# A change to a kernel

A Trainium2 kernel in raw Bass. Each change is traced through the code before it is run; then its result is given, and at the end why.

## The inputs

From the reference program:

~~~python
kernel_name = 'mk_decoder_postln_d1_seqx_r4_4f0264'
~~~

The reference program's inputs, by name, type and shape:

~~~text
x: float32 [1, 2048, 256]
ctx_1024: float32 [1, 1601, 256]
L0_attn_rotation_params: float32 [16, 16]
L0_attn_entangle_params: float32 [16, 16]
L0_xattn_Wq: float32 [256, 256]
L0_xattn_bq: float32 [256]
L0_xattn_Wk: float32 [256, 256]
L0_xattn_bk: float32 [256]
L0_xattn_Wv: float32 [256, 256]
L0_xattn_bv: float32 [256]
L0_xattn_Wo: float32 [256, 256]
L0_xattn_bo: float32 [256]
L0_ffn_weight_q: int8 [256, 256]
L0_ffn_weight_scale: float32 [256]
L0_ffn_bias: float32 [256]
~~~

## The kernel

This version passes the check below. Parts that the changes do not touch are left out, as marked.

~~~python
from contextlib import ExitStack
import math
import numpy as np
import concourse.bass as bass
from concourse import mybir
P = 128
F32 = mybir.dt.float32
F32R = mybir.dt.float32r
BF16 = mybir.dt.bfloat16
I8 = mybir.dt.int8
ALU = mybir.AluOpType
ACT = mybir.ActivationFunctionType
AX = mybir.AxisListType
L, D, H, DH = 2048, 256, 16, 16
NT = L // P
LC = 1601
NCT = (LC + P - 1) // P
CT = D // P
ROWS = 3 * DH
KROWS = ROWS + 2
GROUP = 64
RING = 3
BODY = 6
LOOPS = 2
UNITS = 16
AHEAD = 21
EX_RING = 3
FILL_USES = 2 * AHEAD + 1
BODY_USES = BODY * (2 * UNITS + 2)
CHUNK = 512
NF = 9
EPS = 1e-5
TOPK = int(2 * math.log(L))
NEG = -3.0e38
ROUND = 1.5 * 2.0 ** 23
C1, S1, R2 = math.cos(math.pi / 8), math.sin(math.pi / 8), math.sqrt(0.5)
K_PARTS = [(0, 0), (16, 1), (32, 0)]
Q_PARTS = [(0, 0), (16, 0), (32, 1)]
LOADS = 2 * (len(K_PARTS) + len(Q_PARTS))
LATE_LOADS = 8
# ... lines 41 to 64 left out
def decoder_layer(nc, A, out):
    ctx = ExitStack()
    base = (nc.sbuf_base + 31) // 32 * 32
    KB = 1024
    names = [0]
    def sb(off, shape, dt=F32):
        names[0] += 1
        return nc.alloc_sbuf_tensor_at(f"t{names[0]}", shape, dt, offset=base + off)
    O_X, O_Y, O_KV, O_KQ = 0, 16 * KB, 32 * KB, 64 * KB
    O_SP, O_P, O_OSB, O_V = 88 * KB, 120 * KB, 136 * KB, 140 * KB
    O_T1, O_T2, O_FR, O_S, O_RING = 146 * KB, 160 * KB, 170 * KB, 186 * KB, 191 * KB + 768
    class Region:
        def __init__(self, at, end):
            self.at, self.end = at, end
        def __call__(self, shape, dt=F32):
            size = int(np.prod(shape[1:])) * {F32: 4, F32R: 4, BF16: 2, I8: 1}[dt]
            t = sb(self.at, shape, dt)
            self.at += (size + 31) // 32 * 32
            assert self.at <= self.end, (self.at, self.end)
            return t
    xT = sb(O_Y, [P, CT, L])
    O_FULL, O_HIGH = (O_SP, O_FR), (O_SP + 16 * KB, O_P)
# ... lines 87 to 97 left out
    y_sb = x_sb
    k_ring = [sb(o, [P, L], F32R) for o in (O_KQ, O_KQ + 16 * KB, O_RING)]
    q_ring = [sb(o, [P, L], F32R) for o in (O_KQ + 8 * KB, O_Y, O_RING + 8 * KB)]
    probs = [sb(O_P + 2 * KB * n, [P, CHUNK]) for n in range(8)]
    o_sb = [sb(O_OSB + 2 * KB * n, [P, CHUNK]) for n in range(2)]
    v_ring = [sb(O_Y + 8 * KB + 2 * KB * b, [P, NT, 32]) for b in range(RING)]
    kv = sb(O_KV, [P, NT, 2 * D])
    kvy = sb(O_SP, [P, 16, 2 * D])
    tab_fwd = sb(O_T1, [P, NF, 3, P])
    tab_inv = sb(O_T2, [P, NF, 2, P])
    mid = Region(O_FR, O_FR + 16 * KB)
    attn = [sb(O_V + KB * b, [P, NT, DH]) for b in range(RING)]
    bo_b, ws_b, fb_b = mid([P, D]), mid([P, D]), mid([P, D])
    wffn_int8, wffn = mid([P, CT, D], I8), mid([P, CT, D], BF16)
# ... lines 112 to 132 left out
    csum, gvec, bb, extra = small([P, CT]), small([P, CT]), small([1, 1]), small([1, 1])
    assert base + O_RING + 16 * KB <= 229344
    x1 = sb(O_X, [P, NT, D])
    spec = sb(O_KV, [P, NF, 5, D])
# ... lines 137 to 139 left out
    junk = sb(O_OSB + 8 * KB, [P, 2, D])
    c_marked = [sb(O_X + 512 * n, [16, P]) for n in range(3)]
    cand, own, keep, bar, picked = (sb(O_X + 2 * KB + 64 * n, [16, 16]) for n in range(5))
    spread, all_marked, flags = (sb(O_X + (3 + n) * KB, [16, 16, 16]) for n in range(3))
    all_rest = sb(O_X + 6 * KB, [16, 16, 16])
    gtmp = sb(O_OSB, [P, 2, 2, P])
    c_big = sb(O_OSB, [P, 8, D])
    z = sb(O_SP, [P, NF, 2, D])
    zs_a, zs_b = sb(O_SP + 18 * KB, [P, 14, D]), sb(O_X, [P, 16, D])
    x2 = sb(O_Y, [P, NT, D])
    x2b = sb(O_KV, [P, NT, D])
    TILE_OF = [0, 8] + [t for n in range(1, 8) for t in (n, 16 - n)]
    GROUPS = 4
    xq = sb(O_KV + 16 * KB, [P, 4, D])
    xqc = sb(O_KV + 20 * KB, [P, 4, D])
    xqb = sb(O_KV + 24 * KB, [P, NT, D], BF16)
    xqT = sb(O_KV + 32 * KB, [P, NT, D], BF16)
    y3 = sb(O_SP, [P, NT, D])
    x3 = sb(O_X, [P, NT, D])
    ps = ctx.enter_context(nc.psum_tensor("ps", [P, 8, CHUNK], F32))
    mx_ps = [ps[:, 0:2, :], ps[:, 2:4, :]]
    def ex_bank(e):
        return ps[:, 4 + e % EX_RING, :]
    o_ps = ps[:, 7, :]
    out_t = [t[:, 0, 0:NT * 17].rearrange("p (s c d) -> p s c d", s=4, d=17) for t in mx_ps]
    mt_ps = [t[:, 0, 0:P] for t in mx_ps]
    ks = nc.dram_tensor("k_parts", [2, D, L], F32, kind="Internal").ap()
    qs = nc.dram_tensor("q_parts", [2, D, L], F32, kind="Internal").ap()
    sems = {}
    def S(name):
        if name not in sems:
            sems[name] = ctx.enter_context(nc.semaphore(name))
        return sems[name]
    HALF = L // 2
    PIECES = [(0, 0, slice(0, HALF)), (1, 0, slice(0, HALF)), (0, 0, slice(HALF, L)), (1, 0, slice(HALF, L)),
              (0, 1, slice(0, L)), (1, 1, slice(0, L))]
    CTX_BANKS = (4, 5, 7)
    V_BANK = (1, 2, 3, 0, 1, 2, 5, 6, 3)
    kq_loaded = [S(f"kq_loaded{b}") for b in range(RING)]
    m_rows = [S(f"m_rows{b}") for b in range(RING)]
    parts_out = [S(f"parts_out{c}") for c in range(CT)]
    SLOT_R = {0: 0, 8: 1, 4: 2, 2: 4, 6: 5, 1: 8, 7: 9, 3: 10, 5: 11}
    SLOT_I = {4: 3, 2: 6, 6: 7, 1: 12, 7: 13, 3: 14, 5: 15}
    X_ORDER = [0, 8, 4, 1, 7, 3, 5, 2, 6]
    F_ORDER = [0, 8, 4, 2, 6, 1, 7, 3, 5]
    slot = [zs_a[:, n, :] for n in range(14)] + [zs_b[:, n, :] for n in range(16)]
    F1, F2, G1, G3, SA1, SA2, SB1, SB2 = slot[22:30]
    O = {4: c_big[:, 4, :], 1: y1[:, 4, :], 2: y1[:, 5, :], 3: y1[:, 6, :], 5: y1[:, 7, :], 6: y1[:, 8, :], 7: y1[:, 9, :]}
    SD = c_big[:, 5, :]
    block = ctx.enter_context(nc.Block())
    def load(sp, b, h):
        for r in (0, GROUP):
            for o, m in K_PARTS:
                sp.dma_start(k_ring[b][r + o:r + o + DH, :].bitcast(F32), ks[m, bass.ds(h * DH, DH), :])\
                  .then_inc(kq_loaded[b], 16)
            for o, m in Q_PARTS:
                sp.dma_start(q_ring[b][r + o:r + o + DH, :].bitcast(F32), qs[m, bass.ds(h * DH, DH), :])\
                  .then_inc(kq_loaded[b], 16)
    def mT_uses(it, hb, left=None):
        before = hb * UNITS + 11
        if left is not None:
            before = min(before, left - AHEAD - 1)
        return FILL_USES + 2 + it * BODY_USES + 2 * before + 2 * hb + 1
    def rows(sp, b, uses):
        sp.wait_ge(S("mx_free"), uses + 2)
        for r in (0, GROUP):
            sp.dma_start(q_ring[b][r + ROWS:r + KROWS, :].bitcast(F32).rearrange("p (t i) -> p t i", i=P), mT[:, :])\
              .then_inc(m_rows[b], 16)
    @block.sync
    def _(sp):
# ... lines 210 to 216 left out
        def send_first(ring, parts, m, tile):
            for r in (0, GROUP):
                for o, part in parts:
                    if part == m:
                        sp.dma_start(ring[0][r + o:r + o + DH, :].bitcast(F32), tile[0:DH, :]).then_inc(S("first_loaded"), 16)
# ... lines 222 to 224 left out
        sp.wait_ge(S("k_ones_first"), 1)
        send_first(k_ring, K_PARTS, 0, high[0][1])
        sp.wait_ge(S("low_ready"), 3)
        send_first(q_ring, Q_PARTS, 1, full[0][0])
        sp.wait_ge(S("low_ready"), 4)
        send_first(k_ring, K_PARTS, 1, full[0][1])
        def send_parts(c):
            for m, tiles in enumerate((high[c], full[c])):
                sp.dma_start(qs[m, c * P:(c + 1) * P, :], tiles[0][:, :]).then_inc(parts_out[c], 16)
                sp.dma_start(ks[m, c * P:(c + 1) * P, :], tiles[1][:, :]).then_inc(parts_out[c], 16)
# ... lines 235 to 244 left out
        sp.wait_ge(parts_out[1], 64)
        late = [(block_ones, "tab_block"), (bo_b, "bo_b"), (ws_b, "ws_b"), (fb_b, "fb_b"), (sign, "tab_sign"), (w16, "tab_w16"), (e16, "tab_e16")]
        for t, name in late:
            sp.dma_start(t[:, :], A[name]).then_inc(S("late_in"), 16)
        sp.dma_start(wffn_int8[:, :, :], A["wffnT_bytes"].bitcast(I8).rearrange("(c p) n -> p c n", p=P))\
          .then_inc(S("late_in"), 16)
        assert len(late) + 1 == LATE_LOADS
        sp.wait_ge(S("kv_ps"), NCT)
        sp.wait_ge(S("csum_ready"), CT)
        sp.dma_start(tab_fwd[:, :, :, :], A["tab_fwd"]).then_inc(S("tabs_in"), 16)
        sp.dma_start(tab_inv[:, :, :, :], A["tab_inv"]).then_inc(S("tabs_in"), 16)
        def step(it, hb, more_rows, more_loads, left=None):
            h = it * BODY + hb
            if more_rows:
                rows(sp, (hb + 1) % RING, mT_uses(it, hb, left))
            if more_loads:
                sp.wait_ge(S("quads_done"), (h + 1) * UNITS + 2)
                load(sp, hb % RING, h + RING)
        with sp.Fori(0, LOOPS) as it:
            for hb in range(BODY):
                step(it, hb, True, True)
        for hb in range(H - LOOPS * BODY):
            h = LOOPS * BODY + hb
            step(LOOPS, hb, h + 1 < H, h + RING < H, (H - LOOPS * BODY) * UNITS)
        o_v = out.rearrange("(n p) c -> p n c", p=P)
        stores = 0
        for k in range(GROUPS):
# ... lines 272 to 275 left out
            while tiles:
                n = 2 if len(tiles) > 1 and tiles[1] == tiles[0] + 1 else 1
                r = slice(tiles[0], tiles[0] + n)
                sp.dma_start(o_v[:, r, :], x3[:, r, :]).then_inc(S("stored"), 16)
# ... lines 280 to 282 left out
    def _(pe):
# ... lines 284 to 286 left out
        for e in range(CT):
            for half, (wl, wr) in enumerate(((wkT, wqT), (wvT, wo))):
                for c in range(CT):
                    pe.matmul(ps[:, 4 + e, half * D:(half + 1) * D], wl[:, c, e * P:(e + 1) * P], wr[:, c, :],
                              start=(c == 0), stop=(c == CT - 1))
        for half, (bl, wr) in enumerate(((bkc, wqT), (bvc, wo))):
            for c in range(CT):
                pe.matmul(ps[0:1, 7, half * D:(half + 1) * D], bl[:, c:c + 1], wr[:, c, :],
                          start=(c == 0), stop=(c == CT - 1))
        for e in range(CT):
# ... lines 297 to 302 left out
        def context(n):
            t, half, c = n // 4, n // 2 % 2, n % 2
            if n == 0:
                pe.wait_ge(S("ctx_in"), 16)
                pe.wait_ge(S("ones_set"), 1)
                pe.wait_ge(S("fold_sb"), 5)
                pe.matmul(ps[:, 6, :], ones_row[0:1, :], bias_row[0:1, :], start=True, stop=True)\
                  .then_inc(S("fold_ps"), 1)
            if n % 4 == 0 and t >= 3:
                pe.wait_ge(S("kv_sb"), t - 2)
            m = min(P, LC - t * P)
            last = pe.matmul(ps[0:m, CTX_BANKS[t % 3], half * D:(half + 1) * D], ctxT[:, c, t * P:t * P + m],
                             ab[:, c, half * D:(half + 1) * D], start=(c == 0), stop=(c == CT - 1))
            if n % 4 == 3:
                last.then_inc(S("kv_ps"), 1)
        def maxima(b, half, tile, use, slot):
            pe.wait_ge(S("mx_free"), use + 1)
            for n in range(2):
                k0, r = half * 1024 + n * CHUNK, slice(n * GROUP, n * GROUP + ROWS)
                last = pe.matmul(mx_ps[slot][:, n, :], q_ring[b][r, tile * P:(tile + 1) * P],
                                 k_ring[b][r, k0:k0 + CHUNK], start=True, stop=True)
            last.then_inc(S("mx_ready"), 1)
        def turn_maxima(h, use, slot):
            pe.wait_ge(S("split_ready"), h + 1)
            pe.wait_ge(S("mx_free"), use + 1)
            pe.transpose(mt_ps[slot], msplit[:, :, :].rearrange("p m t -> p (m t)"), ident[:, :])\
              .then_inc(S("mx_ready"), 1)
        def scores(it, n, c):
            hb, j = n // UNITS, n % UNITS
            e = it * (BODY * UNITS * 4) + 4 * n + c
            b = hb % RING
            if j == 0 and c == 0:
                pe.wait_ge(m_rows[b], (it * (BODY // RING) + hb // RING) * 32 + 32)
            pe.wait_ge(S("probs_ready"), e + 1)
            r = slice(c % 2 * GROUP, c % 2 * GROUP + KROWS)
            pe.matmul(ex_bank(4 * n + c), k_ring[b][r, j * P:(j + 1) * P],
                      q_ring[b][r, c * CHUNK:(c + 1) * CHUNK], start=True, stop=True).then_inc(S("scores_ready"), 1)
        def values(it, n):
            hb, j = n // UNITS, n % UNITS
            if j == 0:
                pe.wait_ge(S("o_copied"), it * BODY + hb + 1)
                pe.wait_ge(S("v_ready"), it * BODY + hb + 1)
            pe.wait_ge(S("probs_ready"), (it * (BODY * UNITS) + n) * 4 + 4 + EX_RING)
            for c in range(4):
                last = pe.matmul(o_ps[32 * c:32 * c + 32, :], v_ring[hb % RING][:, j, :],
                                 probs[4 * (n % 2) + c][:, :], start=(j == 0), stop=(j == UNITS - 1))
            last.then_inc(S("quads_done"), 1)
        def turn_out(h, bank, use, slot):
            pe.wait_ge(S("o_copied"), h + 2)
            pe.wait_ge(S("mx_free"), use + 1)
            for s in range(4):
                last = pe.matmul(out_t[slot][:, s, :, :], o_sb[bank][:, s * P:(s + 1) * P], sel[:, :],
                                 start=True, stop=True)
            last.then_inc(S("mx_ready"), 1)
        done, FIRST = 0, 4
        use = 0
        for step in range(2 * AHEAD):
            g, half = step // 2, step % 2
            if step == 0:
                pe.wait_ge(S("first_loaded"), 16 * 12)
            if g == UNITS and half == 0:
                pe.wait_ge(kq_loaded[1], 16 * LOADS)
            if g == UNITS + 1 and half == 0:
                pe.wait_ge(S("consts_in"), 32)
                turn_maxima(0, use, use % 2)
                use += 1
            maxima(g // UNITS, half, g % UNITS, use, use % 2)
            use += 1
            while step >= FIRST and done < 4 * NCT and done * (2 * UNITS + 2 - FIRST) < (step + 1 - FIRST) * 4 * NCT:
                context(done)
                done += 1
        pe.wait_ge(S("fold_sb"), 6)
        pe.wait_ge(S("kv_sb"), NCT)
        pe.wait_ge(S("v_set"), RING)
        pe.wait_ge(S("k_ones"), 2)
        def stretch(it, first, last, use, end=None):
            more = lambda n: end is None or n < end
            for n in range(first, last + 1):
                hb, j = n // UNITS, n % UNITS
                h, g, at = it * BODY + hb, n + AHEAD, it * BODY_USES
                mb = g // UNITS % RING
                values(it, n)
                if more(n + 1):
                    scores(it, n + 1, 3)
                if j == 0 and n:
                    turn_out(h - 1, (hb + 1) % 2, at + use, use % 2)
                    use += 1
                if j == 12 and more(n + UNITS):
                    turn_maxima(h + 1, at + use, use % 2)
                    use += 1
                if more(g):
                    if g % UNITS == 0:
                        nth = it * (BODY // RING) + g // UNITS // RING + (1 if mb else 0)
                        pe.wait_ge(kq_loaded[mb], nth * (16 * LOADS))
                    maxima(mb, 0, g % UNITS, at + use, use % 2)
                    use += 1
                if more(g):
                    maxima(mb, 1, g % UNITS, at + use, use % 2)
                    use += 1
                if more(n + 2):
                    for c in range(EX_RING):
                        scores(it, n + 2, c)
            return use
        for e in range(4 + EX_RING):
            scores(0, e // 4, e % 4)
        use = stretch(0, 0, 0, use)
        with pe.Fori(0, LOOPS) as it:
            stretch(it, 1, BODY * UNITS, use)
        left = (H - LOOPS * BODY) * UNITS
        use = stretch(LOOPS, 1, left - 1, use, left)
        turn_out(H - 1, (H - 1) % 2, LOOPS * BODY_USES + use, use % 2)
        all_uses = LOOPS * BODY_USES + use + 1
        def forward(src, cols, f, re, im):
            yr = src[:, SLOT_R[f], cols]
            odd = f not in (0, 8)
            pe.matmul(re, tab_fwd[:, f, 0, :], yr, start=True, stop=not odd)
            if odd:
                pe.matmul(re, tab_fwd[:, f, 2, :], src[:, SLOT_I[f], cols], start=False, stop=True)
            last = pe.matmul(im, tab_fwd[:, f, 1, :], yr, start=True, stop=not odd)
            if odd:
                last = pe.matmul(im, tab_fwd[:, f, 0, :], src[:, SLOT_I[f], cols], start=False, stop=True)
            return last
        pe.wait_ge(S("tabs_in"), 32)
        pe.wait_ge(S("kvy_ready"), 1)
        pe.wait_ge(S("mx_free"), all_uses + 2)
        pe.wait_ge(S("csum_ready"), CT)
        for c in range(CT):
            last = pe.matmul(ps[0:1, 3, 0:1], csum[:, c:c + 1], gvec[:, c:c + 1], start=(c == 0), stop=(c == CT - 1))
        last.then_inc(S("fold_ps"), 1)
        for n, f in enumerate(X_ORDER):
            if n == 3:
                pe.wait_ge(S("fold_sb"), 7)
            if n >= 4:
                pe.wait_ge(S("kf_sb"), n - 3)
            forward(kvy, slice(0, D), f, ps[:, n % 4, 0:D], ps[:, n % 4, D:2 * D]).then_inc(S("kf_ps"), 1)
        def values_dft(n, bank):
            f = F_ORDER[n]
            forward(kvy, slice(D, 2 * D), f, ps[:, bank, 0:D], ps[:, bank, D:2 * D]).then_inc(S("vf_ps"), 1)
        for n in range(4):
            pe.wait_ge(S("kf_sb"), 6 + n)
            values_dft(n, V_BANK[n])
        pe.wait_ge(S("probs_ready"), H * 64 + EX_RING)
        pe.wait_ge(S("attn_ready"), H + 1)
        for n, f in enumerate(X_ORDER):
# ... lines 447 to 465 left out
        o = ps[:, 0, 0:18].rearrange("p (f m) -> p f m", m=2)
        pe.matmul(o, tab_inv[:, 0, 0, :], rj[:, :, 0:2], start=True, stop=False)
        pe.matmul(o, tab_inv[:, 0, 1, :], rj[:, :, 2:4], start=False, stop=True).then_inc(S("u_ps"), 1)
        pe.wait_ge(S("u_sb"), 1)
        pe.transpose(ps[0:18, 1, 0:P], u_sb[:, :], ident[:, :]).then_inc(S("u_ps"), 1)
        pe.wait_ge(S("u_sb"), 2)
        pe.matmul(ps[0:16, 2, 0:P], w16[:, :], uT[:, :], start=True, stop=True).then_inc(S("corr_ps"), 1)
        values_dft(6, V_BANK[6])
        pe.wait_ge(S("cand_spread"), 1)
        pe.matmul(ps[0:16, 4, 0:2 * P], ones16[0:16, 0:16], spread[:, :, :].rearrange("p b j -> p (b j)"),
                  start=True, stop=True).then_inc(S("cand_all"), 1)
        values_dft(7, V_BANK[7])
        values_dft(8, V_BANK[8])
        pe.wait_ge(S("w_ready"), 1)
        pe.matmul(ps[:, 7, 0:1], ones16[0:16, :], wsum[0:16, :], start=True, stop=True).then_inc(S("wsum_ps"), 1)
        pe.matmul(ps[:, 0, 0:18], w_tiles[:, :], e16[:, :], start=True, stop=True).then_inc(S("h_ps"), 1)
        pe.wait_ge(S("h_sb"), 4)
        o = ps[:, 1, 0:18].rearrange("p (f m) -> p f m", m=2)
        pe.matmul(o, tab_fwd[:, 0, 0, :], hh[:, :, 0:2], start=True, stop=False)
        pe.matmul(o, tab_fwd[:, 0, 1, :], hh[:, :, 2:4], start=False, stop=True).then_inc(S("h_ps"), 1)
        pe.wait_ge(S("vf_sb"), 2 * NF)
        for n, f in enumerate(F_ORDER):
            pe.wait_ge(S("g_ready"), 2 * (n + 1))
            if n >= 6:
                pe.wait_ge(S("z_sb"), n - 5)
            w = D if f in (0, 8) else 2 * D
            o = ps[:, 2 + n % 6, 0:w]
            if f in (0, 8):
                pe.matmul(o, gtab[:, f, 0, :], spec[:, f, 2, :], start=True, stop=False)
                last = pe.matmul(o, gtab[:, f, 1, :], spec[:, f, 3, :], start=False, stop=True)
            else:
                pe.matmul(o, gtab[:, f, 0, :], spec[:, f, 2:4, :].rearrange("p a c -> p (a c)"), start=True, stop=False)
                last = pe.matmul(o, gtab[:, f, 1, :], spec[:, f, 3:5, :].rearrange("p a c -> p (a c)"),
                                 start=False, stop=True)
            last.then_inc(S("z_ps"), 1)
        pe.wait_ge(S("wffn_ready"), 1)
# ... lines 502 to 520 left out
    def _(act):
        act.sem_inc(S("probs_ready"), EX_RING)
        act.sem_inc(S("o_copied"), 1)
        act.dma_start(cols[:, :], A["cols"]).then_inc(S("cols_in"), 16)
        act.dma_start(select[:, :], A["tab_select"]).then_inc(S("consts_in"), 16)
        def take_high(n):
            kq, c, r = PIECES[n]
            act.wait_ge(S("full_ready"), n + 1)
            act.activation(high_r[c][kq][:, r], full[c][kq][:, r], ACT.Copy).then_inc(S("high_ready"), 1)
# ... lines 530 to 537 left out
        act.wait_ge(S("fold_ps"), 2)
        act.activation(bias_b[:, :], ps[:, 6, :], ACT.Copy).then_inc(S("fold_sb"), 1)
        act.wait_ge(S("consts_in"), 16)
        act.activation(identb[:, :], ident[:, :], ACT.Copy).then_inc(S("consts_in"), 16)
        for t in range(NCT):
            if t == 3:
                take_high(4)
                take_high(5)
            if t == 9:
                act.wait_ge(S("ctx_in"), 16)
                for c in range(CT):
                    if c:
                        act.wait_ge(S("csum_ready"), c)
                    act.activation(sum_junk[:, :], ctxT[:, c, :], ACT.Copy, accum_out=csum[:, c:c + 1])\
                       .then_inc(S("csum_ready"), 1)
            act.wait_ge(S("kv_ps"), t + 1)
            if t == NCT - 1:
                act.wait_ge(S("kv_zero"), 1)
            n = min(P, LC - t * P)
            act.activation(kv[0:n, t, :], ps[0:n, CTX_BANKS[t % 3], :], ACT.Copy).then_inc(S("kv_sb"), 1)
        act.wait_ge(parts_out[1], 64)
        def exps(it, n, r):
            e = it * (BODY * UNITS * 4) + 4 * n + r
            if r == 0:
                act.wait_ge(S("quads_done"), it * (BODY * UNITS) + n + 1)
            act.wait_ge(S("scores_ready"), e + 1)
            act.activation(probs[4 * (n % 2) + r][:, :], ex_bank(4 * n + r), ACT.Exp).then_inc(S("probs_ready"), 1)
        def copy_out(h, bank):
            act.wait_ge(S("quads_done"), (h + 1) * UNITS + 2)
            act.activation(o_sb[bank][:, :], o_ps, ACT.Copy).then_inc(S("o_copied"), 1)
        def stretch(it, first, last):
            for n in range(first, last + 1):
                hb, j = n // UNITS, n % UNITS
                exps(it, n, 0)
                exps(it, n, 1)
                if j == 0 and n:
                    copy_out(it * BODY + hb - 1, (hb + 1) % 2)
                exps(it, n, 2)
                exps(it, n, 3)
        stretch(0, 0, 0)
        with act.Fori(0, LOOPS) as it:
            stretch(it, 1, BODY * UNITS)
        stretch(LOOPS, 1, (H - LOOPS * BODY) * UNITS - 1)
        copy_out(H - 1, (H - 1) % 2)
        act.wait_ge(S("fold_ps"), 3)
        act.activation(extra[0:1, :], ps[0:1, 3, 0:1], ACT.Copy).then_inc(S("fold_sb"), 1)
        for n, f in enumerate(X_ORDER):
            act.wait_ge(S("kf_ps"), n + 1)
            act.activation(spec[:, f, 0:2, :], ps[:, n % 4, :].rearrange("p (a c) -> p a c", a=2), ACT.Copy)\
               .then_inc(S("kf_sb"), 1)
            if 1 <= n <= 4:
                g = n - 1
                act.wait_ge(S("nbias_ready"), g + 1)
                for t in (8 + 2 * g, 9 + 2 * g):
                    act.activation(x1[:, t, :], y_sb[:, t, :], ACT.Identity, bias=nbias[:, t:t + 1],
                                   scale=rstd[:, t:t + 1]).then_inc(S("x1_act"), 1)
        def values_spec(n):
            f, b = F_ORDER[n], V_BANK[n]
            act.wait_ge(S("vf_ps"), n + 1)
            act.activation(spec[:, f, 2:4, :], ps[:, b, :].rearrange("p (a c) -> p a c", a=2), ACT.Copy)\
               .then_inc(S("vf_sb"), 1)
            act.activation(spec[:, f, 4, :], ps[:, b, 0:D], ACT.Copy, scale=-1.0).then_inc(S("vf_sb"), 1)
        for n in range(6):
            values_spec(n)
# ... lines 602 to 605 left out
        act.wait_ge(S("nmax_ready"), 1)
        act.activation(e_tiles[:, :], c_tiles[:, :], ACT.Exp, bias=nmax[:, :]).then_inc(S("e_ready"), 1)
        values_spec(8)
        act.wait_ge(S("hf_sb"), 2)
        for n, f in enumerate(F_ORDER):
            if n >= 2:
                act.wait_ge(S("g_ready"), 2 * (n - 1))
            act.activation(gtmp[:, n % 2, :, :], tab_inv[:, f, :, :], ACT.Copy, scale=hf[:, f, 0:1])\
               .then_inc(S("g_tmp"), 1)
        def norm2(k, first, last):
            act.wait_ge(S("nbias2_ready"), k + 1)
            for n in range(4 * k + first, 4 * k + last):
                act.activation(x2[:, n, :], x2[:, n, :], ACT.Identity, bias=nbias[:, n:n + 1],
                               scale=rstd[:, n:n + 1]).then_inc(S("x2_ready"), 1)
# ... lines 620 to 641 left out
    def _(pool):
        chain = [0]
        def link(ins):
            chain[0] += 1
            ins.then_inc(S("pool_chain"), 1)
            pool.wait_ge(S("pool_chain"), chain[0])
        def tt(o, a, b, op):
            return pool.tensor_tensor(o, a, b, op)
        def scaled(o, a, by):
            return pool.tensor_scalar(o, a, by, None, ALU.mult)
        pool.memset(ones_row[:, :], 1.0).then_inc(S("ones_set"), 1)
        pool.memset(kv[:, NCT - 1:NT, :], 0.0).then_inc(S("kv_zero"), 1)
        for b in (1, 2):
            pool.memset(k_ring[b][:, :].bitcast(F32), 1.0).then_inc(S("k_ones"), 1)
        pool.wait_ge(S("full_ready"), 6)
        for b in range(RING):
            pool.memset(v_ring[b][:, :, 16:17], 1.0)
            pool.memset(v_ring[b][:, :, 17:32], 0.0).then_inc(S("v_set"), 1)
# ... lines 660 to 664 left out
        def take_values(h):
            if h >= RING:
                pool.wait_ge(S("quads_done"), (h - RING + 1) * UNITS + 2)
            pool.tensor_copy(v_ring[h % RING][:, :, 0:DH], x_sb[:, :, h * DH:(h + 1) * DH]).then_inc(S("v_ready"), 1)
        def residual(h):
            pool.wait_ge(S("attn_ready"), h + 2)
            tt(y_sb[:, :, h * DH:(h + 1) * DH], attn[h % RING][:, :, :], x_sb[:, :, h * DH:(h + 1) * DH], ALU.add)\
                .then_inc(S("attn_used"), 1)
        def even_side(x, y, s):
            link(tt(s[:, 0:4, :], y[:, 0:4, :], y[:, 4:8, :], ALU.add))
            link(tt(s[:, 4:8, :], y[:, 0:4, :], y[:, 4:8, :], ALU.subtract))
            link(tt(s[:, 8:10, :], s[:, 0:2, :], s[:, 2:4, :], ALU.add))
            link(tt(y[:, 2:4, :], s[:, 0:2, :], s[:, 2:4, :], ALU.subtract))
            link(tt(y[:, 0, :], s[:, 8, :], s[:, 9, :], ALU.add))
            link(tt(y[:, 1, :], s[:, 8, :], s[:, 9, :], ALU.subtract))
            link(tt(s[:, 8, :], s[:, 5, :], s[:, 7, :], ALU.subtract))
            link(tt(s[:, 9, :], s[:, 5, :], s[:, 7, :], ALU.add))
# ... lines 682 to 744 left out
        def difference(g):
            a, b = slice(2 * g, 2 * g + 2), slice(8 + 2 * g, 10 + 2 * g)
            pool.wait_ge(S("x1_dve"), g + 1)
            pool.wait_ge(S("x1_act"), 2 * g + 2)
            tt(y1[:, b, :], x1[:, a, :], x1[:, b, :], ALU.subtract).then_inc(S("y1_diff"), 1)
# ... lines 750 to 769 left out
        Z = lambda f: z[:, f, 1, :]
# ... lines 771 to 785 left out
        def inverse_roots(k, name):
            g = slice(4 * k, 4 * k + 4)
            pool.wait_ge(S(name), k + 1)
            link(pool.tensor_scalar(rstd[:, g], mv[:, g, 1], EPS, None, ALU.add))
            tt(rstd[:, g], rstd[:, g], expo[:, g], ALU.pow).then_inc(S(name + "_root"), 1)
        inverse_roots(0, "var2")
        inverse_roots(1, "var2")
        def with_bias(k):
            g = slice(4 * k, 4 * k + 4)
            pool.wait_ge(S("x2_ready"), min(4 * k + 4, NT - 2))
            if k == GROUPS - 1:
                pool.wait_ge(S("x2_last"), 2)
            tt(x2b[:, g, :], x2[:, g, :], fb_b[:, :].unsqueeze(1).broadcast_to([P, 4, D]), ALU.add)\
                .then_inc(S("x2b_ready"), 1)
        def add_x2(k):
            g = slice(4 * k, 4 * k + 4)
            pool.wait_ge(S("x2b_ready"), k + 1)
            pool.wait_ge(S("y3_made"), 4 * k + 4)
            tt(y3[:, g, :], y3[:, g, :], x2b[:, g, :], ALU.add).then_inc(S("y3_ready"), 1)
# ... lines 805 to 815 left out
    def _(dve):
        chain = [0]
        def link(ins):
            chain[0] += 1
            ins.then_inc(S("dve_chain"), 1)
            dve.wait_ge(S("dve_chain"), chain[0])
        dve.sem_inc(S("mx_free"), 2)
        dve.sem_inc(S("attn_ready"), 1)
        dve.memset(msplit[:, 2:8, :], 0.0)
        dve.memset(k_ring[0][:, :].bitcast(F32), 1.0).then_inc(S("k_ones_first"), 1)
        dve.wait_ge(S("cols_in"), 16)
        def full_piece(n):
            kq, c, r = PIECES[n]
            if kq:
                ins = dve.tensor_scalar(full[c][1][:, r], xT[:, c, r], entc[:, c:c + 1], None, ALU.mult)
            else:
                dve.wait_ge(S(f"xT_in{n // 2}"), 16)
                ins = dve.tensor_scalar(full[c][0][:, r], xT[:, c, r], rotc[:, c:c + 1], float(DH) ** -0.5, ALU.mult, ALU.mult)
            ins.then_inc(S("full_ready"), 1)
        for n in range(4):
            full_piece(n)
        for n in range(4):
# ... lines 838 to 840 left out
            dve.tensor_tensor(full[c][kq][:, r], full[c][kq][:, r], high[c][kq][:, r], ALU.subtract)\
               .then_inc(S("low_ready"), 1)
        def reduce_max(half, g, use, slot):
            dve.wait_ge(S("mx_ready"), use + 1)
            dve.tensor_reduce(mx[:, g // UNITS % 2, g % UNITS, half:half + 1], mx_ps[slot], AX.XY, ALU.max).then_inc(S("mx_free"), 1)
        def negate(h, parity, used):
            dve.wait_ge(S("mx_free"), used + 2)
            dve.tensor_reduce(negm[:, :], mx[:, parity, :, :], AX.X, ALU.max, negate=True).then_inc(S("split_chain"), 1)
            dve.wait_ge(S("split_chain"), h * 2 + 1)
            dve.tensor_copy(msplit_high, negm[:, :]).then_inc(S("split_chain"), 1)
        def split(h):
            dve.wait_ge(S("split_chain"), h * 2 + 2)
            dve.tensor_tensor(msplit[:, 1, :], negm[:, :], msplit[:, 0, :], ALU.subtract)\
               .then_inc(S("split_ready"), 1)
        def copy_turned(use, slot):
            dve.wait_ge(S("mx_ready"), use + 1)
            dve.tensor_copy(mT[:, :], mt_ps[slot][0:2 * NT, :]).then_inc(S("mx_free"), 1)
        def normalise(b, h, bank, use, slot):
            dve.wait_ge(S("mx_ready"), use + 1)
            dve.reciprocal(recip[:, bank, :, :], out_t[slot][:, :, :, 16]).then_inc(S("recip_ready"), 1)
            dve.wait_ge(S("recip_ready"), h + 1)
            dve.wait_ge(S("attn_used"), h + 1)
            dve.tensor_tensor(attn[b][:, :, :].rearrange("p (c s) d -> p s c d", s=4), out_t[slot][:, :, :, 0:DH],
                              recip[:, bank, :, :].unsqueeze(3).broadcast_to([P, 4, 4, DH]), ALU.mult)\
               .then_inc(S("attn_ready"), 1)
            dve.wait_ge(S("attn_ready"), h + 2)
            dve.sem_inc(S("mx_free"), 1)
        use = 0
        for g in range(AHEAD):
            if g == 3:
                full_piece(4)
                full_piece(5)
            if g == UNITS + 1:
                copy_turned(use, use % 2)
                use += 1
            for half in range(2):
                reduce_max(half, g, use, use % 2)
                use += 1
                if g == UNITS and half == 0:
                    split(0)
            if g == UNITS - 1:
                negate(0, 0, use)
        def stretch(it, first, last, use, end=None):
            more = lambda n: end is None or n < end
            for n in range(first, last + 1):
                hb, j = n // UNITS, n % UNITS
                h, g, at = it * BODY + hb, n + AHEAD, it * BODY_USES
                h_max = it * BODY + g // UNITS
                if j == 0 and n:
                    normalise((hb - 1) % RING, h - 1, (hb + 1) % 2, at + use, use % 2)
                    use += 1
                if j == 12 and more(n + UNITS):
                    dve.wait_ge(m_rows[hb % RING], (it * (BODY // RING) + hb // RING) * 32 + 32)
                    copy_turned(at + use, use % 2)
                    use += 1
                for half in range(2):
                    if more(g):
                        reduce_max(half, g, at + use, use % 2)
                        use += 1
                    if half == 0 and g % UNITS == 0 and (more(g) or g == end):
                        split(h_max - 1)
                if g % UNITS == UNITS - 1 and more(g):
                    negate(h_max, g // UNITS % 2, at + use)
                if end is not None and n == end - UNITS + 4:
                    dve.wait_ge(S("attn_used"), H - 1 + RING)
                    for t in range(NT):
                        ins = dve.bn_stats(stats[:, t, 0, :], y_sb[:, t, 0:D - DH])
                    link(ins)
            return use
        use = stretch(0, 0, 0, use)
        with dve.Fori(0, LOOPS) as it:
            stretch(it, 1, BODY * UNITS, use)
        left = (H - LOOPS * BODY) * UNITS
        use = stretch(LOOPS, 1, left - 1, use, left)
        normalise((H - 1) % RING, H - 1, (H - 1) % 2, LOOPS * BODY_USES + use, use % 2)
        def moments(src, tiles, name):
            for t in tiles:
                last = dve.bn_stats(stats[:, t, 0, :], src[:, t, :])
            link(last)
            for t in tiles:
                last = dve.bn_aggr(mv[:, t, :], stats[:, t, 0, :])
            last.then_inc(S(name), 1)
        def norm(dst, src, t):
            return dve.tensor_scalar(dst[:, t, :], src[:, t, :], mv[:, t, 0:1], rstd[:, t:t + 1],
                                     ALU.subtract, ALU.mult)
        dve.wait_ge(S("attn_used"), H + RING)
        y, s = y1, scr1
        def ln1_moments(g):
            tiles = (2 * g, 2 * g + 1, 2 * g + 8, 2 * g + 9)
            for t in tiles:
                last = dve.bn_stats(stats[:, t, 1, :], y_sb[:, t, D - DH:D])
            link(last)
            for t in tiles:
                last = dve.bn_aggr(mv[:, t, :], stats[:, t, :, :].rearrange("p a b -> p (a b)"))
            last.then_inc(S("var1"), 1)
        def ln1_norm(g):
            dve.wait_ge(S("var1_root"), g + 1)
            dve.wait_ge(S("var1"), g + 1)
            r = slice(8 + 2 * g, 10 + 2 * g)
            dve.scalar_tensor_tensor(nbias[:, r], mv[:, r, 0], -1.0, rstd[:, r], ALU.mult, ALU.mult)\
               .then_inc(S("nbias_ready"), 1)
            norm(x1, y_sb, 2 * g)
            norm(x1, y_sb, 2 * g + 1).then_inc(S("x1_dve"), 1)
        def ln1_sums(g):
            dve.wait_ge(S("x1_dve"), g + 1)
            dve.wait_ge(S("x1_act"), 2 * g + 2)
            a, b = slice(2 * g, 2 * g + 2), slice(8 + 2 * g, 10 + 2 * g)
            dve.tensor_tensor(y[:, a, :], x1[:, a, :], x1[:, b, :], ALU.add).then_inc(S("y1_sum"), 1)
        def second_stage(n):
            a, b = slice(2 * n, 2 * n + 2), slice(4 + 2 * n, 6 + 2 * n)
            dve.wait_ge(S("y1_sum"), 3 + n)
            dve.tensor_tensor(s[:, a, :], y[:, a, :], y[:, b, :], ALU.add)
            dve.tensor_tensor(s[:, b, :], y[:, a, :], y[:, b, :], ALU.subtract).then_inc(S("cd_ready"), 1)
# ... lines 954 to 972 left out
        def stt(o, a, by, b, op):
            return dve.scalar_tensor_tensor(o, a, by, b, ALU.mult, op)
        g0 = junk[:, 0, :]
        g1 = junk[:, 1, :]
        v0, v1, v2, v3 = (c_big[:, n, :] for n in range(4))
        for side in range(2):
            b0, p = y[:, 8 + 4 * side, :], 10 + 3 * side
            ca, cb = (C1, S1) if side == 0 else (S1, C1)
            stt(v0, s[:, p + 1, :], R2, b0, ALU.add)
            if side == 0:
                stt(v1, s[:, p + 1, :], -R2, b0, ALU.add)
            else:
                stt(v1, s[:, p + 1, :], R2, b0, ALU.subtract)
            dve.tensor_scalar(g0, s[:, p + 2, :], cb, None, ALU.mult)
            link(dve.tensor_scalar(g1, s[:, p + 2, :], ca, None, ALU.mult))
            stt(v2, s[:, p, :], ca, g0, ALU.add)
            link(stt(v3, s[:, p, :], cb, g1, ALU.subtract))
# ... lines 990 to 992 left out
            if side == 0:
                dve.tensor_tensor(y[:, o + 1, :], v0, v2, ALU.subtract)
                last = dve.tensor_tensor(y[:, o + 3, :], v1, v3, ALU.subtract)
            else:
                dve.tensor_tensor(y[:, o + 1, :], v2, v0, ALU.subtract)
                last = dve.tensor_tensor(y[:, o + 3, :], v3, v1, ALU.subtract)
# ... lines 999 to 1023 left out
        dve.tensor_copy(rj[:, :, 0], ri[:, :, 0]).then_inc(S("rj_ready"), 1)
        dve.tensor_scalar(rj[:, :, 1], ri[:, :, 1], sign[:, 1:2], None, ALU.mult).then_inc(S("rj_ready"), 1)
        dve.tensor_scalar(rj[:, :, 2], ri[:, :, 1], sign[:, 0:1], None, ALU.mult).then_inc(S("rj_ready"), 1)
        dve.tensor_copy(rj[:, :, 3], ri[:, :, 0]).then_inc(S("rj_ready"), 1)
        dve.tensor_copy(wffn[:, :, :], wffn_int8[:, :, :]).then_inc(S("wffn_ready"), 1)
# ... lines 1029 to 1047 left out
        link(dve.max(top[:, 0:8], every))
        dve.tensor_scalar(nmax[:, :], top[:, 0:1], -1.0, None, ALU.mult).then_inc(S("nmax_ready"), 1)
        link(dve.match_replace(flat(all_rest), top[:, 0:8], every, NEG))
        link(dve.max(top[:, 8:16], flat(all_rest)))
# ... lines 1052 to 1075 left out
        dve.tensor_copy(hf[:, :, 0:2], hp2).then_inc(S("hf_sb"), 1)
        dve.tensor_scalar(hf[:, :, 2], hp2[:, :, 1], -1.0, None, ALU.mult).then_inc(S("hf_sb"), 1)
        dve.wait_ge(S("hf_sb"), 2)
        for n, f in enumerate(F_ORDER):
# ... lines 1080 to 1082 left out
        def take(n):
            f = F_ORDER[n]
            dve.wait_ge(S("z_ps"), n + 1)
            r, i = SLOT_R[f], SLOT_I.get(f)
            o = ps[:, 2 + n % 6, :]
            if i is None:
                ins = stt(z[:, f, 0, :], y1[:, r, :], 1.0 / 16, o[:, 0:D], ALU.add)
            else:
                ins = stt(z[:, f, :, :], y1[:, r:i + 1:i - r, :], 1.0 / 8, o.rearrange("p (a c) -> p a c", a=2), ALU.add)
            ins.then_inc(S("z_sb"), 1)
        C = lambda f: z[:, f, 0, :]
        tt = lambda o, a, b, op: dve.tensor_tensor(o, a, b, op)
        E = slot[0:9]
# ... lines 1096 to 1151 left out
        def group_out(k):
            for n in range(2 * k, 2 * k + 2):
                if n == 0:
                    dve.tensor_copy(x2[:, 0, :], E[0])
                    last = dve.tensor_copy(x2[:, 1, :], E[8])
                else:
                    tt(x2[:, 2 * n, :], E[n], O[n], ALU.add)
                    last = tt(x2[:, 2 * n + 1, :], E[n], O[n], ALU.subtract)
            link(last)
            moments(x2, range(4 * k, 4 * k + 4), "var2")
        def negated_mean(k, name, done):
            g = slice(4 * k, 4 * k + 4)
            dve.wait_ge(S(name), k + 1)
            dve.wait_ge(S(name + "_root"), k + 1)
            dve.scalar_tensor_tensor(nbias[:, g], mv[:, g, 0], -1.0, rstd[:, g], ALU.mult, ALU.mult)\
               .then_inc(S(done), 1)
        def scale_out(k):
            dve.wait_ge(S("ffn_ps"), k + 1)
            for n in range(4):
                t = 4 * k + n
                dve.scalar_tensor_tensor(y3[:, t, :], ps[:, 4 + 2 * (k % 2) + n // 2, n % 2 * D:(n % 2 + 1) * D],
                                         xscale[:, t:t + 1], ws_b[:, :], ALU.mult, ALU.mult)\
                   .then_inc(S("y3_made"), 1)
        def moments3(k):
            dve.wait_ge(S("y3_ready"), k + 1)
            moments(y3, range(4 * k, 4 * k + 4), "var3")
# ... lines 1178 to 1219 left out
def kernel(**inputs):
# ... lines 1221 to 1223 left out
    def cols(v):
        return np.ascontiguousarray(v.reshape(CT, P).T)
    def rows_of(v):
        return np.ascontiguousarray(np.broadcast_to(v[None, :], (P, v.shape[0])))
# ... lines 1228 to 1238 left out
    handles = {k: nc.dram_tensor(k, v.shape, mybir.dt.from_np(v.dtype), kind="ExternalInput").ap()
               for k, v in arrays.items()}
    result = nc.dram_tensor("layer_out", [L, D], F32, kind="ExternalOutput").ap()
# ... lines 1242 to 1245 left out
~~~

## The check

Each version is built for the chip and then run in the instruction-level simulator with its race detector on. The run must end, and the outputs must be finite and agree with the reference within bounds. A version can fail by a data race, a semaphore race, a deadlock, NaN or inf, wrong values, a read of memory that it has not written, or a refusal by the build. The simulator fills memory that was never written with NaN and refuses most reads of bytes that still belong to an earlier tile. The race detector takes semaphore waits and drains, with what follows from them, as order. Queue order serves between TensorE's matmuls and transposes, except in the row-tile case below; on another engine it does not order a compute instruction's write after an earlier compute instruction's read, whatever the distance. It also counts as data races, when nothing orders them, two engines on one PSUM bank and 32-partition quadrant, reads included; two matmuls from different row tiles of one tiling mode into one bank and quadrant; and two Pool instructions in which different Q7 cores both read or both write the same 16 partitions, the cores being counted from each operand's start partition. A wait on an engine's compute instruction covers its earlier compute instructions. Most reads of SBUF or PSUM bytes last written under another tensor's name are refused, padding included.

## Change 1, to the kernel above

~~~diff
--- before.py
+++ after.py
@@ -158,8 +158,18 @@
     x3 = sb(O_X, [P, NT, D])
     ps = ctx.enter_context(nc.psum_tensor("ps", [P, 8, CHUNK], F32))
     mx_ps = [ps[:, 0:2, :], ps[:, 2:4, :]]
-    def ex_bank(e):
+    LEFT = (H - LOOPS * BODY) * UNITS
+    LAST_MAX = LEFT - AHEAD - 1
+    WIDE_FROM = 4 * (LAST_MAX + 3)
+    WIDE_RING = (1, 2, 3, 4, 5, 6)
+    def ex_bank(e, left=False):
+        if left and e >= WIDE_FROM:
+            return ps[:, WIDE_RING[(e - WIDE_FROM) % len(WIDE_RING)], :]
         return ps[:, 4 + e % EX_RING, :]
+    def ex_before(e):
+        bank = lambda n: WIDE_RING[(n - WIDE_FROM) % len(WIDE_RING)] if n >= WIDE_FROM else 4 + n % EX_RING
+        same = [n for n in range(e) if bank(n) == bank(e)]
+        return same[-1] if same else None
     o_ps = ps[:, 7, :]
     out_t = [t[:, 0, 0:NT * 17].rearrange("p (s c d) -> p s c d", s=4, d=17) for t in mx_ps]
     mt_ps = [t[:, 0, 0:P] for t in mx_ps]
@@ -171,6 +181,7 @@
             sems[name] = ctx.enter_context(nc.semaphore(name))
         return sems[name]
     HALF = L // 2
+    LAST_USES = FILL_USES + 2 + LOOPS * BODY_USES + 2 * LAST_MAX + (LAST_MAX + UNITS - 12) // UNITS + LAST_MAX // UNITS
     PIECES = [(0, 0, slice(0, HALF)), (1, 0, slice(0, HALF)), (0, 0, slice(HALF, L)), (1, 0, slice(HALF, L)),
               (0, 1, slice(0, L)), (1, 1, slice(0, L))]
     CTX_BANKS = (4, 5, 7)
@@ -322,20 +333,25 @@
                 last = pe.matmul(mx_ps[slot][:, n, :], q_ring[b][r, tile * P:(tile + 1) * P],
                                  k_ring[b][r, k0:k0 + CHUNK], start=True, stop=True)
             last.then_inc(S("mx_ready"), 1)
-        def turn_maxima(h, use, slot):
+        def turn_maxima(h, use, slot, late=False):
             pe.wait_ge(S("split_ready"), h + 1)
-            pe.wait_ge(S("mx_free"), use + 1)
+            pe.wait_ge(S("mx_free"), use + (2 if late else 1))
             pe.transpose(mt_ps[slot], msplit[:, :, :].rearrange("p m t -> p (m t)"), ident[:, :])\
               .then_inc(S("mx_ready"), 1)
-        def scores(it, n, c):
+        def scores(it, n, c, end=None):
             hb, j = n // UNITS, n % UNITS
             e = it * (BODY * UNITS * 4) + 4 * n + c
             b = hb % RING
             if j == 0 and c == 0:
                 pe.wait_ge(m_rows[b], (it * (BODY // RING) + hb // RING) * 32 + 32)
-            pe.wait_ge(S("probs_ready"), e + 1)
+            left = end is not None
+            if left and ex_before(4 * n + c) is None:
+                pe.wait_ge(S("mx_free"), LAST_USES + 2)
+            else:
+                back = 4 * n + c - ex_before(4 * n + c) if left else EX_RING
+                pe.wait_ge(S("probs_ready"), e + EX_RING + 1 - back)
             r = slice(c % 2 * GROUP, c % 2 * GROUP + KROWS)
-            pe.matmul(ex_bank(4 * n + c), k_ring[b][r, j * P:(j + 1) * P],
+            pe.matmul(ex_bank(4 * n + c, left), k_ring[b][r, j * P:(j + 1) * P],
                       q_ring[b][r, c * CHUNK:(c + 1) * CHUNK], start=True, stop=True).then_inc(S("scores_ready"), 1)
         def values(it, n):
             hb, j = n // UNITS, n % UNITS
@@ -347,9 +363,9 @@
                 last = pe.matmul(o_ps[32 * c:32 * c + 32, :], v_ring[hb % RING][:, j, :],
                                  probs[4 * (n % 2) + c][:, :], start=(j == 0), stop=(j == UNITS - 1))
             last.then_inc(S("quads_done"), 1)
-        def turn_out(h, bank, use, slot):
+        def turn_out(h, bank, use, slot, late=False):
             pe.wait_ge(S("o_copied"), h + 2)
-            pe.wait_ge(S("mx_free"), use + 1)
+            pe.wait_ge(S("mx_free"), use + (2 if late else 1))
             for s in range(4):
                 last = pe.matmul(out_t[slot][:, s, :, :], o_sb[bank][:, s * P:(s + 1) * P], sel[:, :],
                                  start=True, stop=True)
@@ -380,15 +396,13 @@
             for n in range(first, last + 1):
                 hb, j = n // UNITS, n % UNITS
                 h, g, at = it * BODY + hb, n + AHEAD, it * BODY_USES
+                late = end is not None and n > LAST_MAX
                 mb = g // UNITS % RING
                 values(it, n)
                 if more(n + 1):
-                    scores(it, n + 1, 3)
-                if j == 0 and n:
-                    turn_out(h - 1, (hb + 1) % 2, at + use, use % 2)
-                    use += 1
+                    scores(it, n + 1, 3, end)
                 if j == 12 and more(n + UNITS):
-                    turn_maxima(h + 1, at + use, use % 2)
+                    turn_maxima(h + 1, at + use, 0 if late else use % 2, late)
                     use += 1
                 if more(g):
                     if g % UNITS == 0:
@@ -396,12 +410,17 @@
                         pe.wait_ge(kq_loaded[mb], nth * (16 * LOADS))
                     maxima(mb, 0, g % UNITS, at + use, use % 2)
                     use += 1
+                if more(n + 2):
+                    scores(it, n + 2, 0, end)
+                    scores(it, n + 2, 1, end)
+                if j == 0 and n:
+                    turn_out(h - 1, (hb + 1) % 2, at + use, 0 if late else use % 2, late)
+                    use += 1
                 if more(g):
                     maxima(mb, 1, g % UNITS, at + use, use % 2)
                     use += 1
                 if more(n + 2):
-                    for c in range(EX_RING):
-                        scores(it, n + 2, c)
+                    scores(it, n + 2, 2, end)
             return use
         for e in range(4 + EX_RING):
             scores(0, e // 4, e % 4)
@@ -410,7 +429,8 @@
             stretch(it, 1, BODY * UNITS, use)
         left = (H - LOOPS * BODY) * UNITS
         use = stretch(LOOPS, 1, left - 1, use, left)
-        turn_out(H - 1, (H - 1) % 2, LOOPS * BODY_USES + use, use % 2)
+        assert LOOPS * BODY_USES + use == LAST_USES + 2
+        turn_out(H - 1, (H - 1) % 2, LOOPS * BODY_USES + use, 0, True)
         all_uses = LOOPS * BODY_USES + use + 1
         def forward(src, cols, f, re, im):
             yr = src[:, SLOT_R[f], cols]
@@ -556,28 +576,27 @@
             n = min(P, LC - t * P)
             act.activation(kv[0:n, t, :], ps[0:n, CTX_BANKS[t % 3], :], ACT.Copy).then_inc(S("kv_sb"), 1)
         act.wait_ge(parts_out[1], 64)
-        def exps(it, n, r):
+        def exps(it, n, r, left=False):
             e = it * (BODY * UNITS * 4) + 4 * n + r
             if r == 0:
                 act.wait_ge(S("quads_done"), it * (BODY * UNITS) + n + 1)
             act.wait_ge(S("scores_ready"), e + 1)
-            act.activation(probs[4 * (n % 2) + r][:, :], ex_bank(4 * n + r), ACT.Exp).then_inc(S("probs_ready"), 1)
+            act.activation(probs[4 * (n % 2) + r][:, :], ex_bank(4 * n + r, left), ACT.Exp).then_inc(S("probs_ready"), 1)
         def copy_out(h, bank):
             act.wait_ge(S("quads_done"), (h + 1) * UNITS + 2)
             act.activation(o_sb[bank][:, :], o_ps, ACT.Copy).then_inc(S("o_copied"), 1)
-        def stretch(it, first, last):
+        def stretch(it, first, last, left=False):
             for n in range(first, last + 1):
                 hb, j = n // UNITS, n % UNITS
-                exps(it, n, 0)
-                exps(it, n, 1)
+                for r in range(3):
+                    exps(it, n, r, left)
                 if j == 0 and n:
                     copy_out(it * BODY + hb - 1, (hb + 1) % 2)
-                exps(it, n, 2)
-                exps(it, n, 3)
+                exps(it, n, 3, left)
         stretch(0, 0, 0)
         with act.Fori(0, LOOPS) as it:
             stretch(it, 1, BODY * UNITS)
-        stretch(LOOPS, 1, (H - LOOPS * BODY) * UNITS - 1)
+        stretch(LOOPS, 1, LEFT - 1, True)
         copy_out(H - 1, (H - 1) % 2)
         act.wait_ge(S("fold_ps"), 3)
         act.activation(extra[0:1, :], ps[0:1, 3, 0:1], ACT.Copy).then_inc(S("fold_sb"), 1)
@@ -886,12 +905,10 @@
                 hb, j = n // UNITS, n % UNITS
                 h, g, at = it * BODY + hb, n + AHEAD, it * BODY_USES
                 h_max = it * BODY + g // UNITS
-                if j == 0 and n:
-                    normalise((hb - 1) % RING, h - 1, (hb + 1) % 2, at + use, use % 2)
-                    use += 1
+                late = end is not None and n > LAST_MAX
                 if j == 12 and more(n + UNITS):
                     dve.wait_ge(m_rows[hb % RING], (it * (BODY // RING) + hb // RING) * 32 + 32)
-                    copy_turned(at + use, use % 2)
+                    copy_turned(at + use, 0 if late else use % 2)
                     use += 1
                 for half in range(2):
                     if more(g):
@@ -899,6 +916,9 @@
                         use += 1
                     if half == 0 and g % UNITS == 0 and (more(g) or g == end):
                         split(h_max - 1)
+                    if half == 0 and j == 0 and n:
+                        normalise((hb - 1) % RING, h - 1, (hb + 1) % 2, at + use, 0 if late else use % 2)
+                        use += 1
                 if g % UNITS == UNITS - 1 and more(g):
                     negate(h_max, g // UNITS % 2, at + use)
                 if end is not None and n == end - UNITS + 4:
@@ -912,7 +932,7 @@
             stretch(it, 1, BODY * UNITS, use)
         left = (H - LOOPS * BODY) * UNITS
         use = stretch(LOOPS, 1, left - 1, use, left)
-        normalise((H - 1) % RING, H - 1, (H - 1) % 2, LOOPS * BODY_USES + use, use % 2)
+        normalise((H - 1) % RING, H - 1, (H - 1) % 2, LOOPS * BODY_USES + use, 0)
         def moments(src, tiles, name):
             for t in tiles:
                 last = dve.bn_stats(stats[:, t, 0, :], src[:, t, :])
~~~

### Trace

1. Hunks in order.
- PSUM: adds `LEFT`, `LAST_MAX`, `WIDE_FROM`, `WIDE_RING`. `ex_bank` gains a six-bank ring (banks 1 to 6) for the tail, and `ex_before` finds the previous score in a bank.
- `LAST_USES`: a count of `mx_free` uses.
- PE `turn_maxima`, `turn_out`: a late form waits `use + 2`.
- PE `scores`: the wait becomes `mx_free` or a computed `probs_ready`.
- PE `stretch`: late slot 0 (bank 0). `turn_out` moves behind maxima 0 and two scores.
- PE tail: an assert, and the last `turn_out` on slot 0.
- ACT: `exps` takes `left`; `copy_out` moves behind the third exp.
- DVE: `normalise` moves between the two reductions; late work uses slot 0.

2. Constants. `LEFT` = 4*16 = 64, `LAST_MAX` = 64-21-1 = 42, `WIDE_FROM` = 4*45 = 180. `FILL_USES` = 43 and `BODY_USES` = 6*34 = 204. `LAST_USES` = 43 + 2 + 408 + 84 + 46//16 + 42//16 = 541.
By hand: the fill gives 43 and unit 0 gives 2, so 45. Two bodies give 408. Tail units 1 to 42 give 84 maxima, turns of maxima at n = 12 and 28, and turns of output at n = 16 and 32. The total is 541, which agrees.
After that come n = 44 (use 541), n = 48 (use 542) and the final turn (use 543). The assert compares 408 + 135 = 543 with 541 + 2 and holds. `all_uses` = 544.

3. Do PE and DVE still number the uses alike? At n = 16 PE issues `maxima(mb, 0...)`, `turn_out`, `maxima(mb, 1...)`. DVE does reduce half 0, `normalise`, reduce half 1. At n = 12 both put the turn of maxima first, then both halves. At n = 44 and n = 48 of the tail no maxima remain, as `more(65)` is false. DVE's `for half` loop still runs and reaches `normalise` at half 0. The numbering agrees in every trip. `at` is even, so the parity slots survive the loop.

4. Does `mT_uses` still hold after the reordering? It counts at j = 12, where no `turn_out` lies. For tail hb = 2, `before` = min(43, 42) = 42, giving 43+2+408+84+4+1 = 542. SP waits for `mx_free` of 544. `mx_free` starts at 2 and use 541 is the 542nd increment, making 544. That is exactly the copy of the last mT.

5. First wide scores. PE trip n = 43 issues `scores(it, 45, 0)` with e = 180 in bank 1, then 181 in bank 2. After them e = 182 goes to bank 3. For those, `ex_before` finds nothing, because below 180 banks are `4 + n % EX_RING`. The wait is `mx_free` >= 543, so 541 uses (0 to 540) are finished.
Use 540 is the n = 42 half 1 maximum on slot 0, and 539 is on slot 1. Both reductions are complete, so banks 1, 2 and 3 have no reader.
Row tiles: e = 180 uses rows from 0, while bank 1 was last written from rows at 64. Different row tiles of one tiling mode need real order when they write one bank and quadrant. PE write, `mx_ready`, DVE reduction, `mx_free`, PE wait supplies it. The same chain covers banks 2 and 3.

6. Transition in banks 4 to 6. e = 183 maps to bank 4, and the last earlier score there is 177 (177 % 3 = 0). 184 follows 178 and 185 follows 179. 186 returns to bank 1 after 180. In each case `back` = 6.
The wait is `e + 3 + 1 - 6`. `probs_ready` starts at 3 and exp of e-6 makes it 3 + (e-6) + 1, the same number. For tail e below 180, `back` = 3 and the wait is the old e + 1. The first tail call is n = 2, c = 3, e = 11, whose predecessor 8 exists.

7. Do writer and reader pick the same bank? PE passes `left` when `end` is given. ACT passes True throughout its tail. The last body trip, n = 96, issues units 97 and 98 under the narrow form, which are tail units 1 and 2. 388 % 3 = 1 and 4 % 3 = 1, so the banks match. The loop offset of 384 is divisible by 3.

8. Can late work in bank 0 meet a wide score? `WIDE_RING` has no 0. `mt_ps[0]` is `t[:, 0, 0:P]` and `out_t[0]` is 272 floats of the same bank. Use 541 waits for 543 (0 to 540 done), use 542 for 544, use 543 for 545. Each therefore follows the previous DVE read of bank 0. ACT never reads bank 0 here. The Trainium skill's PSUM page makes a collision a matter of bank and quadrant, and these are separate banks.

9. Moved `copy_out`. At n = 16 ACT does exps (16,0) to (16,2), then waits `quads_done` for values(15), copies bank 7, and then does exp (16,3). PE issued scores (16,0) to (16,2) at n = 14 and (16,3) at n = 15. None waits for this copy.
values(16) waits `o_copied` >= 2 and all four exps; all arrive. Reuse of `o_sb` is two heads later: `copy_out(h)` waits for values after `turn_out(h-2)` on PE, so that read is covered.

10. Moved `turn_out`: is there a cycle at n = 16? scores(17,3) needs exp 68 and scores(18,0) needs exp 69. scores(18,1) needs exp 70. Their scores were issued at n = 15, and their exps need only values(15) and the finished copy. Then `turn_out` needs `o_copied` and a DVE reduction already fed. DVE blocks in `normalise` only after reduce half 0, whose matmul precedes. scores(18,2) needs exp 71, whose score came earlier in this trip. No cycle remains.

11. `normalise` ends with `dve.sem_inc(S("mx_free"), 1)`, a sequencer instruction. Could it fire before the read of PSUM has ended, or before the new preceding reduction? `dve.wait_ge(S("attn_ready"), h + 2)` stands in front and needs the final multiply's own completion. A wait on that covers the earlier reduction too, so the `mx_free` counts stay cumulative.

12. Late turn of maxima at n = 44: `split_ready` >= 16 is needed. DVE calls `negate(15)` at n = 42 (g = 63) and `split(15)` at n = 43, where `g == end`. The wait on `m_rows[2]` is 4*32+32 = 160, the five heads 2, 5, 8, 11, 14. scores(48,0) waits `m_rows[0]` >= 192, the six heads 0 to 15 by threes. Both are reachable.

13. After the stretch, the transforms write banks 0 to 3. Are wide exps still reading banks 1 to 3? PE first waits `mx_free` >= 546, so `normalise(15)` is done. That followed a turn which waited `o_copied` >= 17. ACT's last copy comes after every exp, so all are covered. Banks 4 to 6 are used after `probs_ready` reaches H*64+3, as far as printed; lines 447 to 465 are left out, but they stand behind that wait.

14. Other shared data. `probs` reuse still rests on `quads_done`, and K/Q ring reloads on `quads_done` after PE's score. `attn_used` at n = 52 needs residual(14), fed by `normalise` at n = 48. No buffer or dtype changes, and each operand keeps its engine and shape. Pool's partly unseen order meets no new wait from PE or DVE.

15. Weighing. The riskiest new access is the score for e = 180 into bank 1, taken from the maxima. `pe.wait_ge(S("mx_free"), LAST_USES + 2)` closes it with the exact count of 541 uses. The next risk, banks 4 to 6 at the transition, closes with `back` = 6. No fault is found, so the forecast is a pass.

Verdict before the run: it passes the check (chance of passing: 90 in 100).

### Result

The version passed the check. It also gave the right result on a Trainium2 chip.

## Why change 1 passed

A near version deadlocked:

~~~text
DeadlockException: Deadlock detected!
simulate(): machine quiescent with 22 timeline(s) still parked — deadlock:
  core 0 I-10097: parked on SemWait { wait: SyncWait { sync_type: semaphore, id: 131, ant_name: Some("mx_ready"), wait_mode: sem_ge_imm, wait_value: Some(543), wait_reg: None }, receive_overhead_ns: 7 }
  core 0 I-481: parked on SemWait { wait: SyncWait { sync_type: semaphore, id: 126, ant_name: Some("x3_ready"), wait_mode: sem_ge_imm, wait_value: Some(4), wait_reg: None }, receive_overhead_ns: 0 }
[cut]
~~~

From that version to this one (the hunks that bear on the fault; 5 others are left out):

~~~diff
--- before.py
+++ after.py
@@ -160,6 +160,7 @@
     mx_ps = [ps[:, 0:2, :], ps[:, 2:4, :]]
     LEFT = (H - LOOPS * BODY) * UNITS
-    WIDE_FROM = 4 * (LEFT - UNITS + 2)
-    WIDE_RING = (0, 1, 2, 3, 4, 5, 6)
+    LAST_MAX = LEFT - AHEAD - 1
+    WIDE_FROM = 4 * (LAST_MAX + 3)
+    WIDE_RING = (1, 2, 3, 4, 5, 6)
     def ex_bank(e, left=False):
         if left and e >= WIDE_FROM:
@@ -181,5 +182,5 @@
         return sems[name]
     HALF = L // 2
-    LAST_USES = FILL_USES + 2 + LOOPS * BODY_USES + 2 * (LEFT - AHEAD - 1) + 2 * (H - LOOPS * BODY - 1)
+    LAST_USES = FILL_USES + 2 + LOOPS * BODY_USES + 2 * LAST_MAX + (LAST_MAX + UNITS - 12) // UNITS + LAST_MAX // UNITS
     PIECES = [(0, 0, slice(0, HALF)), (1, 0, slice(0, HALF)), (0, 0, slice(HALF, L)), (1, 0, slice(HALF, L)),
               (0, 1, slice(0, L)), (1, 1, slice(0, L))]
@@ -363,7 +364,7 @@
                                  probs[4 * (n % 2) + c][:, :], start=(j == 0), stop=(j == UNITS - 1))
             last.then_inc(S("quads_done"), 1)
-        def turn_out(h, bank, use, slot):
+        def turn_out(h, bank, use, slot, late=False):
             pe.wait_ge(S("o_copied"), h + 2)
-            pe.wait_ge(S("mx_free"), use + 1)
+            pe.wait_ge(S("mx_free"), use + (2 if late else 1))
             for s in range(4):
                 last = pe.matmul(out_t[slot][:, s, :, :], o_sb[bank][:, s * P:(s + 1) * P], sel[:, :],
@@ -413,5 +415,5 @@
                     scores(it, n + 2, 1, end)
                 if j == 0 and n:
-                    turn_out(h - 1, (hb + 1) % 2, at + use, use % 2)
+                    turn_out(h - 1, (hb + 1) % 2, at + use, 0 if late else use % 2, late)
                     use += 1
                 if more(g):
@@ -428,6 +430,6 @@
         left = (H - LOOPS * BODY) * UNITS
         use = stretch(LOOPS, 1, left - 1, use, left)
-        assert LOOPS * BODY_USES + use == LAST_USES
-        turn_out(H - 1, (H - 1) % 2, LOOPS * BODY_USES + use, use % 2)
+        assert LOOPS * BODY_USES + use == LAST_USES + 2
+        turn_out(H - 1, (H - 1) % 2, LOOPS * BODY_USES + use, 0, True)
         all_uses = LOOPS * BODY_USES + use + 1
         def forward(src, cols, f, re, im):
@@ -930,5 +933,5 @@
         left = (H - LOOPS * BODY) * UNITS
         use = stretch(LOOPS, 1, left - 1, use, left)
-        normalise((H - 1) % RING, H - 1, (H - 1) % 2, LOOPS * BODY_USES + use, use % 2)
+        normalise((H - 1) % RING, H - 1, (H - 1) % 2, LOOPS * BODY_USES + use, 0)
         def moments(src, tiles, name):
             for t in tiles:
~~~

The order could most easily have broken where a score takes a bank from the maxima while it waits on an `mx_free` count. The rule comes from the code: such a wait may count only uses whose matmuls PE has already issued.

The near version had `WIDE_FROM` = 4 * (64 - 16 + 2) = 200 and `LAST_USES` = 43 + 2 + 408 + 84 + 6 = 543. In trip n = 48, `scores(50, 0)` has e = 200, takes bank 0 and waits for `mx_free` >= 545, so uses 0 to 542 must be finished. Use 542 is the `turn_out` of that same trip, which PE issues after the two scores. DVE stands in `normalise`, waiting for `mx_ready` >= 543, exactly the message's value. The message does not name PE's parked wait; that half follows from the code. The `x3_ready` wait is likely a consequence.

Here the first wide scores come in trip 43 and wait for 541 + 2 = 543. That covers uses 0 to 540, the last issued in trip 42. Bank 0 is out of `WIDE_RING`. The late turns use slot 0 there, each waiting `use + 2` for the previous reader. No wide score therefore needs a later turn.

The trace in hindsight. The forecast was right. Steps 2, 5 and 8 decided it: 541 uses end with the n = 42 maximum, the wait of 543 covers exactly those, and bank 0 stays with the turns. Step 10 hand-traced PE's issue order for a cycle only at n = 16. The case the near run shows, a wide score ahead of `turn_out` at n = 48, is closed only by joining steps 5, 6 and 8: here the score for e = 200 waits on `probs_ready` with `back` = 6. Step 13 rested partly on lines 447 to 465, and step 14 on Pool lines that are left out; the pass in the simulator settles those doubts for the checker, and the correct chip run agrees.

To carry over. When a matmul takes over a PSUM bank after a counted number of uses, check that every counted use is issued before it on the same queue, and that later users of the old ring wait for the previous reader of the bank they use, also where they keep a bank outside the new one.
